# A change to a kernel

A Trainium2 kernel in Tile for eight cores. Each change is traced through the code before it is run; then its result is given, and at the end why.

## The inputs

From the reference program:

~~~python
kernel_name = 'mk_macaron_d1_jaxref_r8_df00b2'
~~~

The reference program's inputs, by name, type and shape, before any split over the cores:

~~~text
L0_attn_x: bfloat16 [4, 512, 128]
L0_attn_Wq: bfloat16 [128, 128]
L0_attn_Wk: bfloat16 [128, 128]
L0_attn_Wv: bfloat16 [128, 128]
L0_ffn_ln1_g: bfloat16 [128]
L0_ffn_ln1_b: bfloat16 [128]
L0_ffn_ln2_g: bfloat16 [128]
L0_ffn_ln2_b: bfloat16 [128]
L0_ffn_wq: bfloat16 [128, 128]
L0_ffn_bq: bfloat16 [128]
L0_ffn_wk: bfloat16 [128, 128]
L0_ffn_bk: bfloat16 [128]
L0_ffn_wv: bfloat16 [128, 128]
L0_ffn_bv: bfloat16 [128]
L0_ffn_wo: bfloat16 [128, 128]
L0_ffn_bo: bfloat16 [128]
L0_ffn_gate_w: bfloat16 [128, 8]
L0_ffn_gate_b: bfloat16 [8]
L0_ffn_w1: bfloat16 [8, 128, 512]
L0_ffn_b1: bfloat16 [8, 512]
L0_ffn_w2: bfloat16 [8, 512, 128]
L0_ffn_b2: bfloat16 [8, 128]
~~~

## The kernel

This version passes the check below. Lines that stand in the diff are not repeated here, as marked.

~~~python
import math
import concourse.bass as bass
from concourse import mybir
from concourse.libnrt import (
    TRN2_NUM_CORES_PER_NODE as NODE,
    PhysicalAddress,
    get_dma_mask_from_physical,
    logical_to_physical_core_id,
)
from concourse.kernels.custom_comms.operand import DstId, remote_transfer
F32 = mybir.dt.float32
F16 = mybir.dt.float16
BF = mybir.dt.bfloat16
I32 = mybir.dt.int32
U32 = mybir.dt.uint32
A = mybir.ActivationFunctionType
O = mybir.AluOpType
X = mybir.AxisListType.X
EPS = 1e-5
SH = 0.25
NEG = -30000.0
C1 = 35.0
ISQ8 = 1.0 / math.sqrt(8.0)
ISQ128 = 1.0 / math.sqrt(128.0)
NE = 8
def input_shard_spec():
    return {"L0_attn_x": (("core_a", "core_b"), None, None)}
def _arms(tc, engines):
    for arm in tc.SwitchCoreId(engines, n=2 * NODE):
        yield arm, arm.logical % 8
def _send(cc, arm, rank, sem, src, dst, n_eng):
    base = arm.logical - arm.logical % 8
    pd = logical_to_physical_core_id(base + rank, arm.node_id_4, trn_type="TRN2")
    m = get_dma_mask_from_physical(arm.pa.phys, pd)
    es = [e for e in range(16) if m >> e & 1][:n_eng]
    assert len(es) == n_eng
    pa = PhysicalAddress.from_phys(pd)
    cc.remote_dma_fused(
        [
            remote_transfer(
                dst_ids=[DstId(rid=pa.rid, pnc=pa.pnc)],
                dma_engine_mask=sum(1 << e for e in es),
                remote_sem=sem.sem,
                src=src,
                dst=dst,
# ... lines 46 to 51 stand in the diff
        self.cp, self.wp, self.ps_s, self.ps_m, self.ps_v = cp, wp, ps_s, ps_m, ps_v
    def mps(self, shape, dt=F32):
        return self.ps_m.tile(shape, dt, tag="m", name="m")
    def load(self):
# ... lines 56 to 83 stand in the diff
        self.b2r, o = self.row[:, o : o + 1024], o + 1024
        self.bor, o = self.row[:, o : o + 128], o + 128
# ... lines 86 to 139 stand in the diff
        nc.tensor.transpose(t[:, 0, :], self.w["Wq"][:], self.identb[:])
        nc.tensor.transpose(t[:, 1, :], self.w["Wk"][:], self.identb[:])
        wt = self.cp.tile([128, 2, 128], BF, name="wqkT")
        nc.vector.tensor_copy(wt[:], t[:])
        a = self.mps([128, 128])
        nc.tensor.matmul(a[:], lhsT=wt[:, 0, :], rhs=wt[:, 1, :], start=True, stop=True)
        self.A2 = self.cp.tile([128, 128], F16, name="A2")
        nc.vector.tensor_scalar(self.A2[:], a[:], ISQ128, None, op0=O.mult)
    def prep_moe(self):
        nc, cp = self.nc, self.cp
        d = cp.tile([128, 1], F32, name="dcol")
        nc.vector.scalar_tensor_tensor(d[:], self.b2, 1.0 / SH, self.g2, op0=O.mult, op1=O.subtract)
# ... lines 152 to 375 stand in the diff
    with (
        tc.tile_pool(name="cp", bufs=1) as cp,
        tc.tile_pool(name="wp", bufs=2) as wp,
        tc.tile_pool(name="ps_s", bufs=2, space=PS) as ps_s,
        tc.tile_pool(name="ps_m", bufs=3, space=PS) as ps_m,
# ... lines 381 to 388 stand in the diff
~~~

## The check

Each version is built for the chip and then run in the instruction-level simulator with its race detector on. The run must end, and the outputs must be finite and agree with the reference within bounds. A version can fail by a data race, a semaphore race, a deadlock, NaN or inf, wrong values, a read of memory that it has not written, or a refusal by the build. The simulator fills memory that was never written with NaN and refuses most reads of bytes that still belong to an earlier tile. Tile gives a tile its slot at its first write; tiles of one tag take their slots in the order in which the code first writes them, while other ready work may be reordered; a deadlock over slots is found when the kernel is built. The race detector takes semaphore waits and drains, with what follows from them, as order. Queue order serves between TensorE's matmuls and transposes, except in the row-tile case below; on another engine it does not order a compute instruction's write after an earlier compute instruction's read, whatever the distance. It also counts as data races, when nothing orders them, two engines on one PSUM bank and 32-partition quadrant, reads included; two matmuls from different row tiles of one tiling mode into one bank and quadrant; and two Pool instructions in which different Q7 cores both read or both write the same 16 partitions, the cores being counted from each operand's start partition. A wait on an engine's compute instruction covers its earlier compute instructions. Most reads of SBUF or PSUM bytes last written under another tensor's name are refused, padding included.

## Change 1, to the kernel above

~~~diff
--- before.py
+++ after.py
@@ -46,6 +46,8 @@
             )
         ]
     )
+QC = [0, 2, 3]
+QN = [128, 64, 64]
 class Kern:
     def __init__(self, tc, ins, out, cp, wp, ps_s, ps_m, ps_v):
         self.tc, self.nc, self.ins, self.out = tc, tc.nc, ins, out
@@ -56,28 +58,31 @@
         nc, tc, cp, ins = self.nc, self.tc, self.cp, self.ins
         p = lambda n: ins["L0_ffn_" + n]
         nc.scalar.preload_act_table_set("natural_log_exp_and_others")
-        self.xb = cp.tile([128, 4, 128], BF, name="xb")
+        self.xb = [cp.tile([128, 128], BF, name=f"xb{i}") for i in range(2)]
+        self.xb23 = cp.tile([128, 2, 128], BF, name="xb23")
         xd = ins["L0_attn_x"]
         for arm, r in _arms(tc, [mybir.EngineType.SP]):
+            h = r & 1
+            nc.sync.dma_start(out=self.xb[0][:], in_=xd[0, h * 128 : h * 128 + 128, :])
             for k in range(2):
-                hh = (r & 1) ^ k
+                hh = h ^ k
                 nc.sync.dma_start(
-                    out=self.xb[:, 2 * k : 2 * k + 2, :],
-                    in_=xd[0, hh * 256 : hh * 256 + 256, :].rearrange("(p j) f -> p j f", j=2),
+                    out=self.xb23[64 * k : 64 * k + 64, :, :],
+                    in_=xd[0, 256:512, :].rearrange("(t s p) f -> s p t f", t=2, s=2)[hh],
                 )
+                if k == 0:
+                    nc.sync.dma_start(out=self.xb[1][:], in_=xd[0, 128 - h * 128 : 256 - h * 128, :])
         self.vb = cp.tile([128, 8], BF, name="vb")
-        for i, n in enumerate(["ln1_g", "ln1_b", "ln2_g", "ln2_b", "bq", "bv"]):
-            eng = nc.scalar if i < 2 else nc.gpsimd
+        for i, n, eng in ((0, "ln1_g", nc.scalar), (1, "ln1_b", nc.scalar), (4, "bq", nc.gpsimd)):
             eng.dma_start(out=self.vb[:, i : i + 1], in_=p(n)[:].rearrange("(p o) -> p o", o=1))
         w = {}
-        for n, eng in (("wk", nc.scalar), ("wq", nc.sync), ("wv", nc.scalar), ("wo", nc.sync)):
+        for n, eng in (("wk", nc.scalar), ("wq", nc.scalar), ("wv", nc.scalar), ("wo", nc.sync)):
             w[n] = cp.tile([128, 128], BF, name=n)
             eng.dma_start(out=w[n][:], in_=p(n)[:, :])
-        for n in ("Wq", "Wk", "Wv"):
-            w[n] = cp.tile([128, 128], BF, name=n)
-            nc.scalar.dma_start(out=w[n][:], in_=ins["L0_attn_" + n][:, :])
+        for i, n in ((5, "bv"), (2, "ln2_g"), (3, "ln2_b")):
+            nc.sync.dma_start(out=self.vb[:, i : i + 1], in_=p(n)[:].rearrange("(p o) -> p o", o=1))
         self.gw = cp.tile([128, 8], BF, name="gw")
-        nc.gpsimd.dma_start(out=self.gw[:], in_=p("gate_w")[:, :])
+        nc.sync.dma_start(out=self.gw[:], in_=p("gate_w")[:, :])
         self.row = cp.tile([1, 8 * 512 + 8 * 128 + 128 + 8], BF, name="row")
         o = 0
         self.b1r, o = self.row[:, o : o + 4096], o + 4096
@@ -86,54 +91,77 @@
         self.gbr = self.row[:, o : o + 8]
         one = lambda ap: ap.rearrange("(o n) -> o n", o=1)
         nc.sync.dma_start(out=self.b1r, in_=one(p("b1")[:, :].flatten()))
-        nc.sync.dma_start(out=self.b2r, in_=one(p("b2")[:, :].flatten()))
         nc.sync.dma_start(out=self.bor, in_=one(p("bo")[:]))
-        nc.gpsimd.dma_start(out=self.gbr, in_=one(p("gate_b")[:]))
         self.w1 = cp.tile([128, 8, 512], BF, name="w1")
         nc.sync.dma_start(out=self.w1[:], in_=p("w1")[:, :, :].rearrange("e h f -> h e f"))
+        nc.sync.dma_start(out=self.gbr, in_=one(p("gate_b")[:]))
+        nc.sync.dma_start(out=self.b2r, in_=one(p("b2")[:, :].flatten()))
+        for n in ("Wq", "Wk", "Wv"):
+            w[n] = cp.tile([128, 128], BF, name=n)
+            nc.sync.dma_start(out=w[n][:], in_=ins["L0_attn_" + n][:, :])
         self.w2 = cp.tile([128, 8, 4, 128], BF, name="w2")
         nc.sync.dma_start(out=self.w2[:], in_=p("w2")[:, :, :].rearrange("e (p c) h -> p e c h", c=4))
         self.w = w
     def consts(self):
         nc, tc, cp = self.nc, self.tc, self.cp
+        G, V = nc.gpsimd, nc.vector
+        self.eps = cp.tile([128, 2], F32, name="epst")
+        V.memset(self.eps[:, 0:1], EPS)
+        V.memset(self.eps[:, 1:2], EPS * EPS)
+        self.mc1 = cp.tile([128, 1], F32, name="mc1")
+        V.memset(self.mc1[:], -C1)
+        self.mh2 = cp.tile([128, 4], F32, name="mh2")
+        V.memset(self.mh2[:], -0.5)
+        self.one1 = cp.tile([1, 128], F16, name="one1")
+        V.memset(self.one1[:], 1.0)
+        self.onesh = cp.tile([1, 128], F16, name="onesh")
+        V.memset(self.onesh[:], 1.0 / (128.0 * SH))
+        self.R = cp.tile([128, 100], F32, name="R")
+        V.memset(self.R[:], 1.0)
+        self.vaug = [[cp.tile([128, 16, 9], F16, name=f"vaug{f}{c}") for c in range(4)] for f in range(2)]
+        self.vaug2 = [cp.tile([128, 129], F16, name=f"vaug2{c}") for c in range(4)]
+        for f in range(2):
+            for c in range(4):
+                if f == 0:
+                    V.memset(self.vaug[f][c][:], 1.0)
         self.ident = cp.tile([128, 128], F16, name="ident")
-        nc.gpsimd.memset(self.ident[:], 1.0)
-        nc.gpsimd.affine_select(out=self.ident[:], in_=self.ident[:], compare_op=O.is_equal, fill=0.0, base=0, pattern=[[-1, 128]], channel_multiplier=1)
+        G.memset(self.ident[:], 1.0)
+        G.affine_select(out=self.ident[:], in_=self.ident[:], compare_op=O.is_equal, fill=0.0, base=0, pattern=[[-1, 128]], channel_multiplier=1)
+        mk = cp.tile([128, 4, 4], F32, name="mk")
+        G.memset(mk[:], ISQ8)
+        G.affine_select(out=mk[:], in_=mk[:], compare_op=O.is_ge, fill=0.0, base=0, pattern=[[-8, 4], [-32, 4]], channel_multiplier=1)
+        G.affine_select(out=mk[:], in_=mk[:], compare_op=O.is_ge, fill=0.0, base=7, pattern=[[8, 4], [32, 4]], channel_multiplier=-1)
+        self.mj = cp.tile([128, 4], F32, name="mj")
+        V.tensor_reduce(self.mj[:], mk[:], axis=X, op=O.add)
+        self.vec = cp.tile([128, 6], F32, name="vec")
+        self.g1, self.b1, self.g2, self.b2, self.bq, self.bv = (self.vec[:, i : i + 1] for i in range(6))
+        V.tensor_copy(self.vec[:, 0:2], self.vb[:, 0:2])
+        V.tensor_copy(self.vec[:, 4:5], self.vb[:, 4:5])
+    def consts2(self):
+        nc, tc, cp = self.nc, self.tc, self.cp
+        G, V = nc.gpsimd, nc.vector
+        for n in (5, 2, 3):
+            G.tensor_copy(self.vec[:, n : n + 1], self.vb[:, n : n + 1])
         self.identb = cp.tile([128, 128], BF, name="identb")
-        nc.gpsimd.tensor_copy(self.identb[:], self.ident[:])
-        mk = cp.tile([128, 4, 4], F32, name="mk")
-        nc.gpsimd.memset(mk[:], ISQ8)
-        nc.gpsimd.affine_select(out=mk[:], in_=mk[:], compare_op=O.is_ge, fill=0.0, base=0, pattern=[[-8, 4], [-32, 4]], channel_multiplier=1)
-        nc.gpsimd.affine_select(out=mk[:], in_=mk[:], compare_op=O.is_ge, fill=0.0, base=7, pattern=[[8, 4], [32, 4]], channel_multiplier=-1)
-        self.mj = cp.tile([128, 4], F32, name="mj")
-        nc.vector.tensor_reduce(self.mj[:], mk[:], axis=X, op=O.add)
-        self.vec = cp.tile([128, 6], F32, name="vec")
-        nc.vector.tensor_copy(self.vec[:], self.vb[:, 0:6])
-        self.g1, self.b1, self.g2, self.b2, self.bq, self.bv = (self.vec[:, i : i + 1] for i in range(6))
-        self.bjq = cp.tile([128, 4], F32, name="bjq")
-        nc.vector.tensor_scalar(self.bjq[:], self.mj[:], self.bq, None, op0=O.mult)
-        self.one1 = cp.tile([1, 128], F16, name="one1")
-        nc.vector.memset(self.one1[:], 1.0)
-        self.onesh = cp.tile([1, 128], F16, name="onesh")
-        nc.vector.memset(self.onesh[:], 1.0 / (128.0 * SH))
-        self.vaug = cp.tile([128, 4, 16, 9], F16, name="vaug")
-        nc.gpsimd.memset(self.vaug[:], 1.0)
-        self.vaug2 = cp.tile([128, 4, 129], F16, name="vaug2")
-        nc.gpsimd.memset(self.vaug2[:], 1.0)
-        self.mc1 = cp.tile([128, 1], F32, name="mc1")
-        nc.gpsimd.memset(self.mc1[:], -C1)
-        self.eps = cp.tile([128, 2], F32, name="epst")
-        nc.gpsimd.memset(self.eps[:, 0:1], EPS)
-        nc.gpsimd.memset(self.eps[:, 1:2], EPS * EPS)
-        self.R = cp.tile([128, 68], F32, name="R")
-        self.tri = cp.tile([128, 2, 2, 128], BF, name="tri")
-        nc.gpsimd.memset(self.tri[:], 1.0)
-        nc.gpsimd.affine_select(out=self.tri[:], in_=self.tri[:], compare_op=O.is_ge, fill=0.0, base=0, pattern=[[-1, 2], [1, 2], [2, 128]], channel_multiplier=-2)
-        self.cond = cp.tile([128, 2], F32, name="cond")
+        G.tensor_copy(self.identb[:], self.ident[:])
+        self.iot = cp.tile([128, 8], F32, name="iot")
+        G.iota(self.iot[:], pattern=[[1, 8]], base=0, channel_multiplier=0, allow_small_or_imprecise_dtypes=True)
+        self.mask1 = cp.tile([128, 128], F16, name="mask1")
+        G.memset(self.mask1[:], 0.0)
+        G.affine_select(out=self.mask1[:], in_=self.mask1[:], compare_op=O.is_ge, fill=NEG, base=0, pattern=[[1, 128]], channel_multiplier=-1)
+        self.mask0 = cp.tile([128, 2, 2, 128], F16, name="mask0")
+        for i in range(2):
+            G.tensor_copy(self.mask0[:, i, i, :], self.mask1[:])
         for arm, r in _arms(tc, [mybir.EngineType.Pool]):
             h = r & 1
-            nc.gpsimd.memset(self.cond[:, 0:1], 0.0 if h == 0 else NEG)
-            nc.gpsimd.memset(self.cond[:, 1:2], 0.0 if h == 1 else NEG)
+            G.memset(self.mask0[:, 0, 1, :], NEG if h else 0.0)
+            G.memset(self.mask0[:, 1, 0, :], 0.0 if h else NEG)
+            if h:
+                G.memset(self.mask1[0:64, 64:128], NEG)
+                G.memset(self.mask1[64:128, 0:64], 0.0)
+        for c in range(4):
+            G.memset(self.vaug2[c][:], 1.0)
+            G.memset(self.vaug[1][c][:], 1.0)
     def prep_attn2(self):
         nc = self.nc
         t = self.mps([128, 2, 128], BF)
@@ -152,224 +180,319 @@
         D = cp.tile([128, 128], F16, name="Dm")
         nc.vector.memset(D[:], 1.0 / 128.0)
         nc.vector.tensor_scalar(D[:], D[:], d[:], None, op0=O.mult)
-        self.W1 = cp.tile([128, 8, 512], F16, name="W1s")
+        self.W1 = [cp.tile([128, 512], F16, name=f"W1s{e}") for e in range(8)]
         self.GW = cp.tile([128, 8], F16, name="GWs")
+        for e in range(8):
+            c = self.mps([128, 512])
+            nc.tensor.matmul(c[:], lhsT=D[:], rhs=self.w1[:, e, :], start=True, stop=False)
+            nc.tensor.matmul(c[:], lhsT=self.onesh[:], rhs=self.b1r[:, e * 512 : e * 512 + 512], start=False, stop=True)
+            nc.vector.scalar_tensor_tensor(self.W1[e][:], self.w1[:, e, :], self.g2, c[:], op0=O.mult, op1=O.add)
+            yield
         g = self.mps([128, 8])
         nc.tensor.matmul(g[:], lhsT=D[:], rhs=self.gw[:], start=True, stop=False)
         nc.tensor.matmul(g[:], lhsT=self.onesh[:], rhs=self.gbr, start=False, stop=True)
         nc.vector.scalar_tensor_tensor(self.GW[:], self.gw[:], self.g2, g[:], op0=O.mult, op1=O.add)
-        for e in range(8):
-            c = self.mps([128, 512])
-            nc.tensor.matmul(c[:], lhsT=D[:], rhs=self.w1[:, e, :], start=True, stop=False)
-            nc.tensor.matmul(c[:], lhsT=self.onesh[:], rhs=self.b1r[:, e * 512 : e * 512 + 512], start=False, stop=True)
-            nc.vector.scalar_tensor_tensor(self.W1[:, e, :], self.w1[:, e, :], self.g2, c[:], op0=O.mult, op1=O.add)
-    def stats(self, mv, src):
+        self.prep_attn2()
+        yield
+    def stats(self, mv, src, n=128):
         nc = self.nc
         st = self.wp.tile([128, 6], F32, tag="st", name="st", bufs=6)
-        nc.vector.bn_stats(st[:], src)
-        nc.vector.bn_aggr(mv, st[:])
-    def rstd(self, out, var, n, double=False):
+        nc.vector.bn_stats(st[0:n], src)
+        nc.vector.bn_aggr(mv, st[0:n])
+    def rstd(self, out, var, n=128, double=False, act=True):
         nc = self.nc
-        l = self.wp.tile([128, 4], F32, tag="ln", name="ln", bufs=6)
-        if double:
-            nc.scalar.activation(l[:, 0:n], var, A.Ln, scale=1.0 + EPS, bias=self.eps[:, 1:2])
+        l = self.wp.tile([128, 1], F32, tag="ln", name="ln", bufs=8)
+        if act:
+            bias = self.eps[0:n, 1:2] if double else self.eps[0:n, 0:1]
+            nc.scalar.activation(l[0:n], var, A.Ln, scale=1.0 + EPS if double else 1.0, bias=bias)
+            nc.scalar.activation(out, l[0:n], A.Exp, scale=-0.5)
         else:
-            nc.scalar.activation(l[:, 0:n], var, A.Ln, scale=1.0, bias=self.eps[:, 0:1])
-        nc.scalar.activation(out, l[:, 0:n], A.Exp, scale=-0.5)
-    def ffn(self, xs, slot, x1):
+            if double:
+                nc.vector.tensor_scalar(l[0:n], var, 1.0 + EPS, EPS * EPS, op0=O.mult, op1=O.add)
+            else:
+                nc.vector.tensor_scalar(l[0:n], var, EPS, None, op0=O.add)
+            nc.gpsimd.tensor_tensor(out, l[0:n], self.mh2[0:n, 0:1], op=O.pow)
+    def new_ffn(self, f, xs):
+        cp = self.cp
+        s = type("S", (), {})()
+        s.f, s.xs = f, xs
+        s.kT = [cp.tile([128, 128], F16, name=f"kT{f}{c}") for c in range(4)]
+        s.Q = [cp.tile([128, 4, QN[t]], F16, name=f"Q{f}{t}") for t in range(3)]
+        s.h0 = [cp.tile([QN[t], 128], F32, name=f"h0{f}{t}") for t in range(3)]
+        s.r0 = [cp.tile([QN[t], 1], F32, name=f"r0{f}{t}") for t in range(3)]
+        s.started = [False] * 3
+        return s
+    def front(self, s, c, act):
         nc, wp = self.nc, self.wp
-        mv = wp.tile([128, 4, 2], F32, tag="mv", name="mv")
-        r1 = wp.tile([128, 4], F32, tag="r1", name="r1")
-        r0 = wp.tile([128, 2], F32, tag="r0", name="r0")
-        xn = wp.tile([128, 4, 128], F16, tag="xn", name="xn")
-        tp = self.mps([128, 4, 128], F16)
-        hnT = wp.tile([128, 512], F16, tag="hnT", name="hnT")
-        for a in range(2):
-            for t in (2 * a, 2 * a + 1):
-                self.stats(mv[:, t, :], xs[:, t, :])
-            self.rstd(r1[:, 2 * a : 2 * a + 2], mv[:, 2 * a : 2 * a + 2, 1], 2, double=True)
-            for t in (2 * a, 2 * a + 1):
-                nc.vector.tensor_scalar(xn[:, t, :], xs[:, t, :], mv[:, t, 0:1], r1[:, t : t + 1], op0=O.subtract, op1=O.mult)
-                nc.tensor.transpose(tp[:, t, :], xn[:, t, :], self.ident[:])
-            h = slice(256 * a, 256 * a + 256)
-            nc.scalar.activation(hnT[:, h], tp[:, 2 * a : 2 * a + 2, :].rearrange("p t f -> p (t f)"), A.Identity, scale=self.g1, bias=self.b1)
-        q = self.mps([128, 256])
-        nc.tensor.matmul(q[:], lhsT=self.w["wq"][:], rhs=hnT[:, 0:256], start=True, stop=True)
-        k = self.mps([128, 512])
-        nc.tensor.matmul(k[:], lhsT=self.w["wk"][:], rhs=hnT[:], start=True, stop=True)
-        qT = wp.tile([128, 256], F16, tag="qT", name="qT")
-        nc.scalar.copy(qT[:], q[:])
-        kT = wp.tile([128, 512], F16, tag="kT", name="kT")
-        nc.vector.tensor_copy(kT[:], k[:])
-        Qbd = wp.tile([128, 2, 4, 128], F16, tag="Qbd", name="Qbd")
-        for j in range(4):
-            nc.vector.tensor_scalar(Qbd[:, :, j, :], qT[:].rearrange("p (t f) -> p t f", t=2), self.mj[:, j : j + 1], self.bjq[:, j : j + 1], op0=O.mult, op1=O.add)
-        v = self.mps([128, 4, 128])
-        for t in range(4):
-            nc.tensor.matmul(v[:, t, :], lhsT=hnT[:, t * 128 : t * 128 + 128], rhs=self.w["wv"][:], start=True, stop=True)
-        nc.vector.tensor_copy(self.vaug[:, :, :, 0:8], v[:].rearrange("p t (h d) -> p t h d", d=8))
-        h0 = wp.tile([128, 2, 128], F32, tag="h0", name="h0")
-        self.rstd(r0[:], mv[:, 0:2, 1], 2)
-        for t in range(2):
-            nc.vector.tensor_scalar(h0[:, t, :], xs[:, t, :], mv[:, t, 0:1], r0[:, t : t + 1], op0=O.subtract, op1=O.mult)
-        pvs = []
-        for qt in range(2):
-            pv = self.ps_v.tile([128, 16, 9], F32, tag="pv", name="pv")
-            pvs.append(pv)
-            for kc in range(4):
-                for gp in range(2):
-                    S = self.ps_s.tile([128, 2, 512], F32, tag="S", name="S")
-                    for gg in range(2):
-                        g = 2 * gp + gg
-                        rows = slice(32 * g, 32 * g + 32)
-                        nc.tensor.matmul(S[:, gg, :], lhsT=kT[rows, kc * 128 : kc * 128 + 128], rhs=Qbd[rows, qt, :, :].rearrange("p j q -> p (j q)"), start=True, stop=True)
-                    P = wp.tile([128, 8, 128], BF, tag="P", name="P", bufs=6)
-                    nc.scalar.activation(P[:].rearrange("p h q -> p (h q)"), S[:].rearrange("p a b -> p (a b)"), A.Exp, bias=self.mc1[:])
-                    for hh in range(8):
-                        hd = 8 * gp + hh
-                        nc.tensor.matmul(pv[:, hd, :], lhsT=P[:, hh, :], rhs=self.vaug[:, kc, hd, :], start=(kc == 0 and hd == 0), stop=(kc == 3), skip_group_check=True)
-            if qt == 0 and slot == 0:
-                self.prep_moe()
-                self.prep_attn2()
-        for qt in range(2):
-            self.tail(qt, pvs[qt], slot, xs, h0, x1)
-    def tail(self, qt, pv, slot, xs, h0, x1):
+        x = s.xs[c]
+        mv = wp.tile([128, 2], F32, tag="mvf", name="mvf", bufs=4)
+        r1 = wp.tile([128, 1], F32, tag="r1f", name="r1f", bufs=4)
+        self.stats(mv[:], x)
+        self.rstd(r1[:], mv[:, 1:2], double=True, act=act)
+        xn = wp.tile([128, 128], F16, tag="xnf", name="xnf")
+        nc.vector.tensor_scalar(xn[:], x, mv[:, 0:1], r1[:], op0=O.subtract, op1=O.mult)
+        tp = self.mps([128, 128], F16)
+        nc.tensor.transpose(tp[:], xn[:], self.ident[:])
+        hnT = wp.tile([128, 128], F16, tag="hnT", name="hnT", bufs=3)
+        if act:
+            nc.scalar.activation(hnT[:], tp[:], A.Identity, scale=self.g1, bias=self.b1)
+        else:
+            nc.vector.tensor_scalar(hnT[:], tp[:], self.g1, self.b1, op0=O.mult, op1=O.add)
+        qt = QC.index(c) if c in QC else None
+        n = QN[qt] if qt is not None else 0
+        kq = self.mps([128, 2, 128])
+        if n:
+            nc.tensor.matmul(kq[:, 0, 0:n], lhsT=self.w["wq"][:], rhs=hnT[:, 0:n], start=True, stop=True)
+        nc.tensor.matmul(kq[:, 1, :], lhsT=self.w["wk"][:], rhs=hnT[:], start=True, stop=True)
+        if n:
+            nc.vector.scalar_tensor_tensor(
+                s.Q[qt][:], kq[:, 0, 0:n].unsqueeze(1).to_broadcast([128, 4, n]), self.bq,
+                self.mj[:].unsqueeze(2).to_broadcast([128, 4, n]), op0=O.add, op1=O.mult,
+            )
+        if act:
+            nc.scalar.copy(s.kT[c][:], kq[:, 1, :])
+        else:
+            nc.vector.tensor_copy(s.kT[c][:], kq[:, 1, :])
+        v = self.mps([128, 128])
+        nc.tensor.matmul(v[:], lhsT=hnT[:], rhs=self.w["wv"][:], start=True, stop=True)
+        nc.vector.tensor_copy(self.vaug[s.f][c][:, :, 0:8], v[:].rearrange("p (h d) -> p h d", d=8))
+        if n:
+            self.rstd(s.r0[qt][:], mv[0:n, 1:2], n=n, act=act)
+            nc.gpsimd.tensor_scalar(s.h0[qt][:], x[0:n], mv[0:n, 0:1], s.r0[qt][:], op0=O.subtract, op1=O.mult)
+    def exp_step(self, s, qt, c, gp):
         nc, wp = self.nc, self.wp
-        last = qt == 1
-        rec = self.R[:, slot * 32 + qt * 16 : slot * 32 + qt * 16 + 16]
+        n = QN[qt]
+        pv = self.V[0:n, qt, :, :]
+        if not s.started[qt]:
+            s.started[qt] = True
+            nc.vector.memset(pv, 0.0)
+        S = self.ps_s.tile([128, 2, 512], F32, tag="S", name="S")
+        gs = [0, 1, 2, 3] if gp is None else [2 * gp, 2 * gp + 1]
+        flat = S[:].rearrange("p a b -> p (a b)")
+        w = 4 * n
+        for g in gs if gp is not None else (0, 2, 1, 3):
+            rows = slice(32 * g, 32 * g + 32)
+            i = gs.index(g)
+            nc.tensor.matmul(flat[:, i * w : i * w + w], lhsT=s.kT[c][rows, :], rhs=s.Q[qt][rows, :, :].rearrange("p j q -> p (j q)"), start=True, stop=True)
+        P = wp.tile([128, 1024], BF, tag="P", name="P", bufs=6)
+        nc.scalar.activation(P[:], flat, A.Exp, bias=self.mc1[:])
+        for i in range(1024 // n):
+            hd = gs[0] * 4 + i
+            nc.tensor.matmul(pv[:, hd, :], lhsT=P[:, i * n : i * n + n], rhs=self.vaug[s.f][c][:, hd, :], start=False, stop=False, skip_group_check=True)
+    def steps(self, s, qt, cs):
+        for c in cs:
+            for gp in (0, 1) if QN[qt] == 128 else (None,):
+                self.exp_step(s, qt, c, gp)
+                yield
+    def tail(self, s, qt, dst, act, n_act):
+        nc, wp = self.nc, self.wp
+        n = QN[qt]
+        pv = self.V[0:n, qt, :, :]
+        c0 = s.f * 48 + qt * 16
+        rec = self.R[0:n, c0 : c0 + 16]
         nc.vector.reciprocal(rec, pv[:, :, 8])
         on = wp.tile([128, 16, 8], F16, tag="on", name="on")
-        nc.vector.tensor_tensor(on[:], pv[:, :, 0:8], rec.unsqueeze(2).to_broadcast([128, 16, 8]), op=O.mult)
+        nc.vector.tensor_tensor(on[0:n], pv[:, :, 0:8], rec.unsqueeze(2).to_broadcast([n, 16, 8]), op=O.mult)
         tp = self.mps([128, 128], F16)
-        nc.tensor.transpose(tp[:], on[:].rearrange("p h d -> p (h d)"), self.ident[:])
+        nc.tensor.transpose(tp[:, 0:n], on[0:n].rearrange("p h d -> p (h d)"), self.ident[0:n, 0:n])
         oT = wp.tile([128, 128], F16, tag="oT", name="oT")
-        nc.vector.tensor_scalar(oT[:], tp[:], self.bv, None, op0=O.add)
+        nc.vector.tensor_scalar(oT[:, 0:n], tp[:, 0:n], self.bv, None, op0=O.add)
         pr = self.mps([128, 128])
-        nc.tensor.matmul(pr[:], lhsT=self.one1[:], rhs=self.bor, start=True, stop=False)
-        nc.tensor.matmul(pr[:], lhsT=oT[:], rhs=self.w["wo"][:], start=False, stop=True)
+        nc.tensor.matmul(pr[0:n], lhsT=self.one1[:, 0:n], rhs=self.bor, start=True, stop=False)
+        nc.tensor.matmul(pr[0:n], lhsT=oT[:, 0:n], rhs=self.w["wo"][:], start=False, stop=True)
         xff = wp.tile([128, 128], F32, tag="xff", name="xff")
-        nc.vector.tensor_tensor(xff[:], pr[:], h0[:, qt, :], op=O.add)
+        nc.vector.tensor_tensor(xff[0:n], pr[0:n], s.h0[qt][:], op=O.add)
+        yield
         mv = wp.tile([128, 2], F32, tag="mv2", name="mv2")
-        self.stats(mv[:], xff[:])
+        self.stats(mv[0:n], xff[0:n], n)
         r2 = wp.tile([128, 1], F32, tag="r2", name="r2")
-        self.rstd(r2[:], mv[:, 1:2], 1)
+        self.rstd(r2[0:n], mv[0:n, 1:2], n=n, act=act)
         xn2 = wp.tile([128, 128], F16, tag="xn2", name="xn2")
-        nc.vector.tensor_scalar(xn2[:], xff[:], mv[:, 0:1], r2[:], op0=O.subtract, op1=O.mult)
+        nc.vector.tensor_scalar(xn2[0:n], xff[0:n], mv[0:n, 0:1], r2[0:n], op0=O.subtract, op1=O.mult)
         tp2 = self.mps([128, 128], F16)
-        nc.tensor.transpose(tp2[:], xn2[:], self.ident[:])
+        nc.tensor.transpose(tp2[:, 0:n], xn2[0:n], self.ident[0:n, 0:n])
         xsT = wp.tile([128, 128], F16, tag="xsT", name="xsT")
-        nc.vector.tensor_scalar(xsT[:], tp2[:], SH, None, op0=O.add)
+        nc.vector.tensor_scalar(xsT[:, 0:n], tp2[:, 0:n], SH, None, op0=O.add)
+        yield
+        eb = 512 // (4 * n)
+        mids = {}
+        def mid(e0):
+            m = self.mps([128, eb, 4, n])
+            for i in range(eb):
+                for c in range(4):
+                    nc.tensor.matmul(m[:, i, c, :], lhsT=self.W1[e0 + i][:, c::4], rhs=xsT[:, 0:n], start=True, stop=True)
+            mids[e0] = m
         lg = self.mps([128, 8])
-        nc.tensor.matmul(lg[:], lhsT=xsT[:], rhs=self.GW[:], start=True, stop=True)
+        nc.tensor.matmul(lg[0:n], lhsT=xsT[:, 0:n], rhs=self.GW[:], start=True, stop=True)
         lgs = wp.tile([128, 8], F32, tag="lgs", name="lgs")
-        nc.vector.tensor_copy(lgs[:], lg[:])
+        nc.vector.tensor_copy(lgs[0:n], lg[0:n])
         mx = wp.tile([128, 8], F32, tag="mx", name="mx")
-        nc.vector.max(mx[:], lgs[:])
+        nc.vector.max(mx[0:n], lgs[0:n])
         ix = wp.tile([128, 8], U32, tag="ix", name="ix")
-        nc.vector.max_index(ix[:], mx[:], lgs[:])
+        nc.vector.max_index(ix[0:n], mx[0:n], lgs[0:n])
         ixf = wp.tile([128, 1], F32, tag="ixf", name="ixf")
-        nc.vector.tensor_copy(ixf[:], ix[:, 0:1])
+        nc.gpsimd.tensor_copy(ixf[0:n], ix[0:n, 0:1])
         mh = wp.tile([128, 8], F32, tag="mh", name="mh")
-        nc.vector.tensor_scalar(mh[:], self.iot[:], ixf[:], 0.5, op0=O.is_equal, op1=O.mult)
+        nc.gpsimd.tensor_scalar(mh[0:n], self.iot[0:n], ixf[0:n], 0.5, op0=O.is_equal, op1=O.mult)
         acc = wp.tile([128, 128], F32, tag="acc", name="acc", bufs=4)
-        nc.vector.scalar_tensor_tensor(acc[:], xff[:], 0.5, xs[:, qt, :], op0=O.mult, op1=O.add)
-        for e in range(8):
-            mid = self.mps([128, 4, 128])
-            for c in range(4):
-                nc.tensor.matmul(mid[:, c, :], lhsT=self.W1[:, e, c::4], rhs=xsT[:], start=True, stop=True)
-            mr = wp.tile([128, 4, 128], F16, tag="mr", name="mr", bufs=3)
-            if last and e % 2 == 0:
-                nc.scalar.activation(mr[:], mid[:], A.Relu)
+        nc.vector.scalar_tensor_tensor(acc[0:n], xff[0:n], 0.5, s.xs[QC[qt]][0:n], op0=O.mult, op1=O.add)
+        mid(0)
+        yield
+        for e0 in range(0, 8, eb):
+            m = mids[e0]
+            mr = wp.tile([128, eb, 4, n], F16, tag="mr%d" % n, name="mr", bufs=3)
+            k = e0 // eb
+            if (k + 1) * n_act // (8 // eb) > k * n_act // (8 // eb):
+                nc.scalar.activation(mr[:], m[:], A.Relu)
             else:
-                nc.vector.tensor_scalar(mr[:], mid[:], 0.0, None, op0=O.max)
-            y = self.mps([128, 128])
-            nc.tensor.matmul(y[:], lhsT=self.one1[:], rhs=self.b2r[:, e * 128 : e * 128 + 128], start=True, stop=False)
-            for c in range(4):
-                nc.tensor.matmul(y[:], lhsT=mr[:, c, :], rhs=self.w2[:, e, c, :], start=False, stop=(c == 3))
-            if e == 7:
-                nxt = x1[:, qt, :]
-            else:
-                a2 = wp.tile([128, 128], F32, tag="acc", name="acc", bufs=4)
-                nxt = a2[:]
-            nc.vector.scalar_tensor_tensor(nxt, y[:], mh[:, e : e + 1], acc[:], op0=O.mult, op1=O.add)
-            if e < 7:
-                acc = a2
-        self.after_tile(qt)
-    def attn2(self, x1, x2):
+                nc.vector.tensor_scalar(mr[:], m[:], 0.0, None, op0=O.max)
+            if e0 + eb < 8:
+                mid(e0 + eb)
+            y = self.mps([128, eb, 128])
+            for i in range(eb):
+                e = e0 + i
+                nc.tensor.matmul(y[0:n, i, :], lhsT=self.one1[:, 0:n], rhs=self.b2r[:, e * 128 : e * 128 + 128], start=True, stop=False)
+                for c in range(4):
+                    nc.tensor.matmul(y[0:n, i, :], lhsT=mr[:, i, c, :], rhs=self.w2[:, e, c, :], start=False, stop=(c == 3))
+            for i in range(eb):
+                e = e0 + i
+                if e == 7:
+                    nxt = dst
+                else:
+                    a2 = wp.tile([128, 128], F32, tag="acc", name="acc", bufs=4)
+                    nxt = a2[0:n]
+                nc.vector.scalar_tensor_tensor(nxt, y[0:n, i, :], mh[0:n, e : e + 1], acc[0:n], op0=O.mult, op1=O.add)
+                if e < 7:
+                    acc = a2
+            yield
+    def attn2(self, ph, act):
         nc, wp = self.nc, self.wp
-        mv = wp.tile([128, 4, 2], F32, tag="mv", name="mv")
-        r = wp.tile([128, 4], F32, tag="r1", name="r1")
-        xn = wp.tile([128, 4, 128], F16, tag="xn", name="xn")
-        xT = wp.tile([128, 512], F16, tag="hnT", name="hnT")
-        for t in range(4):
-            self.stats(mv[:, t, :], x1[t])
-            self.rstd(r[:, t : t + 1], mv[:, t, 1:2], 1)
-            nc.vector.tensor_scalar(xn[:, t, :], x1[t], mv[:, t, 0:1], r[:, t : t + 1], op0=O.subtract, op1=O.mult)
+        x1 = self.x1
+        cs = ([0, 1], [2], [3])[ph]
+        for c in cs:
+            mv = wp.tile([128, 2], F32, tag="mvf", name="mvf", bufs=4)
+            r = wp.tile([128, 1], F32, tag="r1f", name="r1f", bufs=4)
+            self.stats(mv[:], x1[c][:])
+            self.rstd(r[:], mv[:, 1:2], act=act)
+            xn = wp.tile([128, 128], F16, tag="xnf", name="xnf")
+            nc.vector.tensor_scalar(xn[:], x1[c][:], mv[:, 0:1], r[:], op0=O.subtract, op1=O.mult)
             tp = self.mps([128, 128], F16)
-            nc.tensor.transpose(tp[:], xn[:, t, :], self.ident[:])
-            nc.vector.tensor_copy(xT[:, t * 128 : t * 128 + 128], tp[:])
-        GT = wp.tile([128, 512], F16, tag="GT", name="GT")
-        for a in range(2):
-            h = slice(256 * a, 256 * a + 256)
-            g = self.mps([128, 256])
-            nc.tensor.matmul(g[:], lhsT=self.A2[:], rhs=xT[:, h], start=True, stop=True)
-            nc.scalar.copy(GT[:, h], g[:])
-            v = self.mps([128, 2, 128])
-            for t in range(2):
-                tt = 2 * a + t
-                nc.tensor.matmul(v[:, t, :], lhsT=xT[:, tt * 128 : tt * 128 + 128], rhs=self.w["Wv"][:], start=True, stop=True)
-            nc.vector.tensor_copy(self.vaug2[:, 2 * a : 2 * a + 2, 0:128], v[:])
-        P = {}
-        for ka in range(2):
-            S = self.ps_s.tile([128, 2, 512], F32, tag="S", name="S")
-            for t in range(2):
-                kt = 2 * ka + t
-                nc.tensor.matmul(S[:, t, :], lhsT=xT[:, kt * 128 : kt * 128 + 128], rhs=GT[:], start=True, stop=True)
-            for qa in (ka, 1 - ka):
-                pt = wp.tile([128, 2, 256], BF, tag="P", name="P", bufs=6)
-                src = S[:, :, qa * 256 : qa * 256 + 256]
-                if qa == ka:
-                    nc.scalar.activation(pt[:], src, A.Exp)
-                    nc.vector.tensor_tensor(pt[:], pt[:], self.tri[:].rearrange("p a b q -> p a (b q)"), op=O.mult)
-                else:
-                    nc.scalar.activation(pt[:], src, A.Exp, bias=self.cond[:, ka : ka + 1])
-                P[ka, qa] = pt
-        for qt in range(4):
-            qa, qi = qt // 2, qt % 2
+            nc.tensor.transpose(tp[:], xn[:], self.ident[:])
+            nc.vector.tensor_copy(self.xT[c][:], tp[:])
+            yield
+        nq = 128 * len(cs)
+        GT = wp.tile([128, 256], F16, tag="GT", name="GT")
+        for i, c in enumerate(cs):
+            g = self.mps([128, 128])
+            nc.tensor.matmul(g[:], lhsT=self.A2[:], rhs=self.xT[c][:], start=True, stop=True)
+            nc.vector.tensor_copy(GT[:, i * 128 : i * 128 + 128], g[:])
+        ks = list(range(cs[-1] + 1))
+        S = self.mps([128, len(ks), nq])
+        if ph == 0:
+            nc.tensor.matmul(S[:].rearrange("p a b -> p (a b)"), lhsT=self.ident[:], rhs=self.mask0[:].rearrange("p a b q -> p (a b q)"), start=True, stop=False, skip_group_check=True)
+            for k in ks:
+                nc.tensor.matmul(S[:, k, :], lhsT=self.xT[k][:], rhs=GT[:, 0:nq], start=False, stop=True, skip_group_check=True)
+        else:
+            for k in ks:
+                last = k == cs[0]
+                if last:
+                    nc.tensor.matmul(S[:, k, :], lhsT=self.ident[:], rhs=self.mask1[:], start=True, stop=False)
+                nc.tensor.matmul(S[:, k, :], lhsT=self.xT[k][:], rhs=GT[:, 0:nq], start=not last, stop=True)
+        for c in cs:
+            v = self.mps([128, 128])
+            nc.tensor.matmul(v[:], lhsT=self.xT[c][:], rhs=self.w["Wv"][:], start=True, stop=True)
+            nc.vector.tensor_copy(self.vaug2[c][:, 0:128], v[:])
+        P = wp.tile([128, 4, 128], BF, tag="P2", name="P2")
+        P = P[:].rearrange("p a b -> p (a b)")[:, 0 : len(ks) * nq].rearrange("p (k q) -> p k q", k=len(ks))
+        nc.scalar.activation(P, S[:], A.Exp)
+        yield
+        for i, c in enumerate(cs):
             o = self.mps([128, 129])
-            for kt in range(4):
-                nc.tensor.matmul(o[:], lhsT=P[kt // 2, qa][:, kt % 2, qi * 128 : qi * 128 + 128], rhs=self.vaug2[:, kt, :], start=(kt == 0), stop=(kt == 3))
-            rec = self.R[:, 64 + qt : 65 + qt]
+            for k in ks:
+                nc.tensor.matmul(o[:], lhsT=P[:, k, i * 128 : i * 128 + 128], rhs=self.vaug2[k][:], start=(k == 0), stop=(k == ks[-1]))
+            rec = self.R[:, 96 + c : 97 + c]
             nc.vector.reciprocal(rec, o[:, 128:129])
-            nc.vector.scalar_tensor_tensor(x2[:, qt, :], o[:, 0:128], rec, x1[qt], op0=O.mult, op1=O.add)
+            nc.vector.scalar_tensor_tensor(self.x2[c][:], o[:, 0:128], rec, x1[c][:], op0=O.mult, op1=O.add)
+            yield
     def forward(self):
         nc, tc, cp = self.nc, self.tc, self.cp
-        x1 = cp.tile([128, 2, 128], F32, name="x1")
-        xo = cp.tile([128, 2, 128], F32, name="xo")
-        x2 = cp.tile([128, 4, 128], F32, name="x2")
-        res = cp.tile([128, 2, 128], BF, name="res")
-        allr = cp.tile([128, 8, 2, 128], BF, name="allr")
-        with tc.collective(replica_groups=[list(range(8))], shared_outs=[xo[:], allr[:]], sems=3) as cc:
+        self.x1 = [cp.tile([128, 128], F32, name=f"x1{c}") for c in range(4)]
+        self.x2 = [cp.tile([128, 128], F32, name=f"x2{c}") for c in range(4)]
+        self.xT = [cp.tile([128, 128], F16, name=f"xT{c}") for c in range(4)]
+        res = [cp.tile([QN[t], 128], BF, name=f"res{t}") for t in range(3)]
+        allr = [cp.tile([QN[t], 8, 128], BF, name=f"allr{t}") for t in range(3)]
+        x1 = self.x1
+        xdst = [x1[1][:], x1[2][64:128, :], x1[3][64:128, :]]
+        self.V = self.ps_v.tile([128, 3, 16, 9], F32, name="V")
+        with tc.collective(replica_groups=[list(range(8))], shared_outs=xdst + [a[:] for a in allr], sems=6) as cc:
             def send1(qt):
                 for arm, r in _arms(tc, [mybir.EngineType.Pool]):
-                    _send(cc, arm, r ^ 1, cc.sems[qt], x1[:, qt, :], xo[:, qt, :], 16)
-            self.after_tile = send1
-            self.ffn(self.xb, 0, x1)
-            for qt in range(2):
-                cc.wait_inc(cc.sems[qt], 16, acquire=[xo[:, qt, :]])
-            self.attn2([x1[:, 0, :], x1[:, 1, :], xo[:, 0, :], xo[:, 1, :]], x2)
+                    _send(cc, arm, r ^ 1, cc.sems[qt], x1[QC[qt]][0 : QN[qt], :], xdst[qt], 16)
             def send2(qt):
                 for arm, r in _arms(tc, [mybir.EngineType.Pool]):
-                    _send(cc, arm, 0, cc.sems[2], res[:, qt, :], allr[:, r, qt, :], NE)
-            self.after_tile = send2
-            self.ffn(x2, 1, res)
+                    _send(cc, arm, 0, cc.sems[3 + qt], res[qt][:], allr[qt][:, r, :], NE)
+            xs1 = [self.xb[0][:], self.xb[1][:], self.xb23[:, 0, :], self.xb23[:, 1, :]]
+            s1 = self.new_ffn(0, xs1)
+            s2 = self.new_ffn(1, [t[:] for t in self.x2])
+            def run(g, k=10**9):
+                for _ in range(k):
+                    if next(g, "end") == "end":
+                        return False
+                return True
+            def par(a, b, ka=1, kb=1):
+                while True:
+                    x = run(a, ka)
+                    y = run(b, kb)
+                    if not x and not y:
+                        return
+            def chain1(qt, act, n_act, fact):
+                yield from self.tail(s1, qt, x1[QC[qt]][0 : QN[qt], :], act, n_act)
+                send1(qt)
+                yield
+                cc.wait_inc(cc.sems[qt], 16, acquire=[xdst[qt]])
+                yield from self.attn2(qt, act)
+                for c in ([0, 1], [2], [3])[qt]:
+                    self.front(s2, c, fact)
+                    yield
+            def chain2(qt, act, n_act):
+                yield from self.tail(s2, qt, res[qt][:], act, n_act)
+                send2(qt)
+                yield
+            def seq(*gs):
+                for g in gs:
+                    yield from g
+            for c in range(4):
+                self.front(s1, c, c == 0)
+                if c == 0:
+                    first = self.steps(s1, 0, [0, 1, 2, 3])
+                    run(first, 1)
+            self.consts2()
+            par(first, self.prep_moe())
+            c0 = chain1(0, False, 0, False)
+            par(self.steps(s1, 1, range(4)), c0, 1, 2)
+            par(self.steps(s1, 2, range(4)), c0, 1, 2)
+            c1 = chain1(1, False, 0, False)
+            run(c1)
+            c2 = chain1(2, False, 2, True)
+            par(c2, seq(self.steps(s2, 0, [0, 1]), self.steps(s2, 1, [0, 1]), self.steps(s2, 0, [2]), self.steps(s2, 1, [2])))
+            run(self.steps(s2, 0, [3]))
+            run(self.steps(s2, 1, [3]))
+            d0, d1 = chain2(0, False, 0), chain2(1, False, 0)
+            par(self.steps(s2, 2, range(4)), d0, 1, 2)
+            run(d0)
+            run(d1)
+            run(chain2(2, True, 2))
             for arm, r in _arms(tc, [mybir.EngineType.Pool, mybir.EngineType.SP]):
                 if r == 0:
-                    cc.wait_inc(cc.sems[2], 16 * NE, acquire=[allr[:]])
-                    nc.sync.dma_start(
-                        out=self.out[:, :, :].rearrange("b (r p j) f -> p (b r) (j f)", r=2, j=2),
-                        in_=allr[:].rearrange("p r j f -> p r (j f)"),
-                    )
+                    for qt in range(3):
+                        n = QN[qt]
+                        lo = (0, 256, 384)[qt]
+                        cc.wait_inc(cc.sems[3 + qt], 8 * NE, acquire=[allr[qt][:]])
+                        for h in range(2):
+                            nc.sync.dma_start(
+                                out=self.out[:, lo + h * n : lo + h * n + n, :].rearrange("b p f -> p b f"),
+                                in_=allr[qt][:, h::2, :],
+                            )
 def kernel(tc, ins, outs):
     nc = tc.nc
     PS = bass.MemoryType.PSUM
@@ -381,8 +504,6 @@
         tc.tile_pool(name="ps_v", bufs=1, space=PS) as ps_v,
     ):
         k = Kern(tc, ins, outs[0], cp, wp, ps_s, ps_m, ps_v)
-        k.iot = cp.tile([128, 8], F32, name="iot")
-        nc.gpsimd.iota(k.iot[:], pattern=[[1, 8]], base=0, channel_multiplier=0, allow_small_or_imprecise_dtypes=True)
         k.load()
         k.consts()
         k.forward()
~~~

### Trace

Step 1. The hunks in order.
- `QC`, `QN`: attention query tiles become one of 128 rows and two of 64.
- `load`: `xb[0]`, `xb[1]`, `xb23` replace `xb`; DMAs move between the SP, ACT and Pool queues.
- - `consts`/`consts2`: DVE memsets, `vaug` and `vaug2` split per chunk, `mask0`/`mask1` replacing `tri`/`cond`, a Pool memset that starts at partition 64.
- `prep_moe`: becomes a generator, with `W1` as eight tiles.
- `stats`, `rstd`: row count, and a Pool `pow` path.
- `new_ffn`, `front`, `exp_step`, `steps`: per-chunk K, Q, V; one PSUM tile `V`; the S layout for n = 64.
- `tail`: row count n, `eb` experts per tile. `attn2`: three phases, mask added by matmul.
- `forward`: six semaphores, split sends, interleaved generators. `kernel`: `iot` moves to `consts2`.

Step 2. Input loads. Is every byte of `xb23` written? For k = 0 the DMA fills `xb23[0:64, :, :]`, for k = 1 `xb23[64:128, :, :]`, each from a view of shape (64, 2, 128). `(t s p)` over 256 rows with t = 2, s = 2 gives p = 64, and index `hh` picks s. `xb[0]` and `xb[1]` take rows 0–127 and 128–255 in an order set by h. All bytes are covered.

Step 3. `vec`. `consts` copies columns 0:2 and 4:5; `consts2` copies 5, 2, 3. The first `front` uses `g1`, `b1`, `bq` (columns 0, 1, 4), already traced. `bv` and `g2` are used in `tail` and `prep_moe`, both after `self.consts2()`. `iot`, `identb` and the masks also come before their first readers. No unwritten read here.

Step 4. Pool memsets in `consts2`. Which Q7 core handles which partitions, counted from the operand's start?
- `G.memset(self.mask0[:, 1, 0, :], ...)` starts at partition 0, so core 4 writes 64–79 and core 7 writes 112–127.
- On cores with h = 1, `G.memset(self.mask1[64:128, 0:64], 0.0)` starts at partition 64, so by the check's counting core 0 writes 64–79 and core 3 writes 112–127.
- Then `G.memset(self.vaug2[c][:], 1.0)` starts at 0 again, with core 4 on 64–79.

The Trainium skill's GPSIMD page says consecutive Pool instructions are no barrier between the Q7 cores. The `mask1` memset and the `vaug2` memsets touch different tensors, so no data dependency calls for a wait between them. The check counts two such writes to the same 16 partitions as a race. What the end of the switch arm emits is not printed, but the `mask0` memset before it, in the same arm, is also independent of this one. This is a likely race, conditional on no wait arising from elsewhere.

Step 5. PSUM space. `ps_s`: two slots of [128, 2, 512] F32, 4 KiB each, so 4 banks. `ps_m`: 3 banks. `V`: 3·16·9·4 = 1728 bytes, so 1 bank. Eight in all. The largest `m` tiles are [128, 512] F32, 2048 bytes; at n = 64, `eb` = 512/256 = 2 and `m` is [128, 2, 4, 64], again 2048 bytes. It fits.

Step 6. `V` accumulation. `nc.vector.memset(pv, 0.0)` comes first and the matmuls have `start=False`. Bits clear: the first matmul overwrites. Bits set: it adds onto zero. The second FFN zeroes after the first tail's read. No `first_mm` touches this bank, since `V` owns it alone, so the three column groups do not clear each other. DVE against PE on the one tensor is ordered by bank tracking. The values hold.

Step 7. S for n = 128. `gs` is [0, 1] or [2, 3], w = 4·128 = 512. g = 0 writes columns 0:512 (bank 0), g = 1 writes 512:1024 (bank 1). Different row tiles, different banks: clean.

Step 8. S for n = 64, with gp = None. `gs` = [0, 1, 2, 3], w = 256, issue order (0, 2, 1, 3).
- g = 0: `kT[0:32]`, row tile 0, columns 0:256, bytes 0–1023, bank 0.
- g = 2: row tile 2, columns 512:768, bank 1.
- g = 1: `kT[32:64]`, row tile 1, columns 256:512, bytes 1024–2047, bank 0.
- g = 3: row tile 3, columns 768:1024, bank 1.

Each `lhsT` has 128 columns, so each output covers all four quadrants. So g = 0 and g = 1 are two matmuls of different row tiles, one tiling mode (K = 32, M = 128), in one bank and the same quadrants; likewise g = 2 and g = 3. Is there a wait between them? They read the same `kT[c]` and `Q[qt]`, already waited for by g = 0; the slot is taken at g = 0; the columns are disjoint. Nothing demands a semaphore.

Does the intervening matmul separate them? Queue order is not granted across row tiles, and g = 2 is itself another row tile. The Trainium skill's PSUM page states that different row tiles cannot access one bank at the same time, that software must synchronise them, and that such writes were measured to raise the collision error. The interleaved issue order narrows the overlap but makes no order. This is reached on every core, in `self.steps(s1, 1, range(4))`.

Step 9. Semaphores. `send1` on `sems[qt]` uses 16 engines and the wait is 16. `send2` uses 8 engines from each of 8 ranks, 64, and the wait is `8 * NE` = 64. The old wait of 128 served two sends per rank. Six semaphores are indexed 0–5. Counts agree.

Step 10. Interleaving and slots. `par(self.steps(s1, 1, range(4)), c0, 1, 2)` runs until both are exhausted, so `c0` ends there, and `s2.kT[0]`, `s2.kT[1]`, `s2.Q[0]` precede their use. The `steps` generators take no `m` tile, so `mid(e0 + eb)`, the current `m` and `y` need at most three slots. `s2.Q[1]` comes from `c1`. No cycle is seen.

Step 11. Operands. The `Q` instruction has one PSUM tensor input, `kq`, and one SBUF input, `mj`. `ixf`, `mh`, `h0` and `pow` on Pool read only SBUF. `attn2` phase 0 opens one whole-bank group with the mask and then adds: correct.

Step 12. Weighing. The row-tile pairs of Step 8 are present on every schedule, on all cores, and no printed line orders them. The Pool memset of Step 4 may be reported earlier, on odd cores, and belongs to the same class. Values, counts and space close. The forecast is a data race on a PSUM bank, or on the Pool writes before it.

Verdict before the run: it fails with a data race (chance of passing: 7 in 100).

### Result

The version failed with a data race.

~~~text
concourse.bass_interp.WorkerRaceCondition: Worker process crashed during simulation: 1 (exit code 1), 2 (exit code 1), 3 (exit code 1), 4 (exit code 1), 5 (exit code 1), 6 (exit code 1), 7 (exit code 1), 8 (exit code 1)
Worker 1 raised bass_rust.PsumBankConflict: PSUM bank conflict (core 0): PE WRITE(S_2314) and the earlier PE WRITE(S_2314) both use PSUM bank 0, partitions 0-31, and nothing orders them: the earlier instruction is PE instruction #212 and engine PE is only synchronized with PE instructions through #186. PSUM collision: two Tensor Engine matmuls from different row tiles (stationary operands at SBUF partitions 0 and 32, tiling mode 32x128) write the same PSUM bank quadrant (partitions 0-127 and 0-127) without ordering. The PE array runs different row tiles of one tiling mode concurrently; on trn2 [cut]
Prior Instruction I-2315 :  PE Matmult out=[dt.float32@S_2314_set:[[1024, 128], [1, 256]]] in=[dt.float16@Q01_1238_set:[[256, 32], [1, 256]], dt.float16@kT00_1233_set:[[128, 32], [1, 128]]] start_tensor_calc=True stop_tensor_calc=True tile_size=(32, 128) tile_position=(0, 0) ldweights=False  layer=timed_kernel
Current Instruction I-2317 :  PE Matmult out=[dt.float32@S_2314_set+256:[[1024, 128], [1, 256]]] in=[dt.float16@Q01_1238_set+8192:[[256, 32], [1, 256]], dt.float16@kT00_1233_set+4096:[[128, 32], [1, 128]]] start_tensor_calc=True stop_tensor_calc=True tile_size=(32, 128) tile_position=(32, 0) ldweights=False  layer=timed_kernel
Prior Instruction Traceback:
File "kernel.py", line 509, in kernel
k.forward()
File "kernel.py", line 472, in forward
par(self.steps(s1, 1, range(4)), c0, 1, 2)
File "kernel.py", line 444, in par
x = run(a, ka)
File "kernel.py", line 439, in run
if next(g, "en
~~~

## Trying a fix

Step 8 already found this fault. I-2315 is its g = 0 matmul at tile_position (0, 0), and I-2317 is g = 1 at (32, 0), 256 columns later in `S_2314`. The Pool memset at partition 64 from Step 4 is replaced too, though the message does not report it.

~~~diff
--- before.py
+++ after.py
@@ -159,5 +159,5 @@
             if h:
                 G.memset(self.mask1[0:64, 64:128], NEG)
-                G.memset(self.mask1[64:128, 0:64], 0.0)
+                G.affine_select(out=self.mask1[:, 0:64], in_=self.mask1[:, 0:64], compare_op=O.is_ge, fill=0.0, base=4032, pattern=[[1, 64]], channel_multiplier=-64)
         for c in range(4):
             G.memset(self.vaug2[c][:], 1.0)
@@ -260,5 +260,5 @@
             self.rstd(s.r0[qt][:], mv[0:n, 1:2], n=n, act=act)
             nc.gpsimd.tensor_scalar(s.h0[qt][:], x[0:n], mv[0:n, 0:1], s.r0[qt][:], op0=O.subtract, op1=O.mult)
-    def exp_step(self, s, qt, c, gp):
+    def exp_step(self, s, qt, cs, gp):
         nc, wp = self.nc, self.wp
         n = QN[qt]
@@ -268,20 +268,24 @@
             nc.vector.memset(pv, 0.0)
         S = self.ps_s.tile([128, 2, 512], F32, tag="S", name="S")
-        gs = [0, 1, 2, 3] if gp is None else [2 * gp, 2 * gp + 1]
         flat = S[:].rearrange("p a b -> p (a b)")
         w = 4 * n
-        for g in gs if gp is not None else (0, 2, 1, 3):
+        for i in range(2):
+            g = 2 * gp + i
             rows = slice(32 * g, 32 * g + 32)
-            i = gs.index(g)
-            nc.tensor.matmul(flat[:, i * w : i * w + w], lhsT=s.kT[c][rows, :], rhs=s.Q[qt][rows, :, :].rearrange("p j q -> p (j q)"), start=True, stop=True)
+            for kk, c in enumerate(cs):
+                lo = i * 512 + kk * w
+                nc.tensor.matmul(flat[:, lo : lo + w], lhsT=s.kT[c][rows, :], rhs=s.Q[qt][rows, :, :].rearrange("p j q -> p (j q)"), start=True, stop=True)
         P = wp.tile([128, 1024], BF, tag="P", name="P", bufs=6)
         nc.scalar.activation(P[:], flat, A.Exp, bias=self.mc1[:])
-        for i in range(1024 // n):
-            hd = gs[0] * 4 + i
-            nc.tensor.matmul(pv[:, hd, :], lhsT=P[:, i * n : i * n + n], rhs=self.vaug[s.f][c][:, hd, :], start=False, stop=False, skip_group_check=True)
+        for kk, c in enumerate(cs):
+            for i in range(8):
+                hd = 8 * gp + i
+                lo = (i // 4) * 512 + kk * w + (i % 4) * n
+                nc.tensor.matmul(pv[:, hd, :], lhsT=P[:, lo : lo + n], rhs=self.vaug[s.f][c][:, hd, :], start=False, stop=False, skip_group_check=True)
     def steps(self, s, qt, cs):
-        for c in cs:
-            for gp in (0, 1) if QN[qt] == 128 else (None,):
-                self.exp_step(s, qt, c, gp)
+        m = 128 // QN[qt]
+        for k in range(0, len(cs), m):
+            for gp in range(2):
+                self.exp_step(s, qt, cs[k : k + m], gp)
                 yield
     def tail(self, s, qt, dst, act, n_act):
@@ -475,7 +479,7 @@
             run(c1)
             c2 = chain1(2, False, 2, True)
-            par(c2, seq(self.steps(s2, 0, [0, 1]), self.steps(s2, 1, [0, 1]), self.steps(s2, 0, [2]), self.steps(s2, 1, [2])))
+            par(c2, seq(self.steps(s2, 0, [0, 1]), self.steps(s2, 1, [0, 1]), self.steps(s2, 0, [2])))
             run(self.steps(s2, 0, [3]))
-            run(self.steps(s2, 1, [3]))
+            run(self.steps(s2, 1, [2, 3]))
             d0, d1 = chain2(0, False, 0), chain2(1, False, 0)
             par(self.steps(s2, 2, range(4)), d0, 1, 2)
~~~

A 64-row step now takes two chunks and two head groups, so each bank of `S` receives one row tile and all 1024 columns are still written. Chunk 2 of `s2` waits to be paired with chunk 3. The select keeps partitions up to 63 and zeroes the rest, from partition 0. PSUM space, step counts and semaphores stay as they were. The risks are a wrong head or chunk index, and a second fault in the split exchange or in the accumulation in `V`. Chance of passing: 66 in 100.

The patched version passed the check.

The run confirms that each bank of `S` now takes one row tile on every step; the patched version was not run on a chip. The patch cures the fault and keeps the 64-row tiles and the full 1024-column exponentials. It gives up the interleaving with `c2` of the one `s2` step for query tile 1 and chunk 2; that work now follows `c2`, paired with chunk 3. The `affine_select` hunk was not tested alone, so the run does not prove that it was needed.

## Why change 1 failed

The rule that decides is on the Trainium skill's PSUM page: software must synchronise matmuls from different row tiles into one bank. Before the change, `S[:, gg, :]` gave each row group 512 floats, a whole bank. The hazard is real on a chip too: for such writes the page measured error 1004 from four columns per matmul upward. That the same happens here, where the g = 2 matmul is issued between the two, is inferred.

The trace in hindsight. The forecast before the run was right, and Step 8 decided it.

Step 4's "a likely race" was neither reported nor ruled out: the failing run stopped at the PSUM conflict, and the patched version replaces the memset that starts at partition 64. That step was conditional on no wait arising from elsewhere, as it said. Step 12's "may be reported earlier, on odd cores" is not seen either, since the message printed is Worker 1's, on core 0. The counts in Steps 5, 7, 8 and 9 hold.

To carry over. When a change narrows the matmul outputs packed into a PSUM tile, recompute which bank each row tile writes: two row tiles of one tiling mode whose outputs share a quadrant need separate banks, a real wait or an explicit drain, and another matmul issued between them is not one of these.
